# A change to a kernel

A Trainium2 kernel in raw Bass. Each change is traced through the code before it is run; then its result is given, and at the end why.

## The inputs

The reference program's inputs, by name, type and shape:

~~~text
x: float32 [16, 128, 512]
ctx_1024: float32 [16, 2048, 512]
L0_xattn_Wq: float32 [512, 512]
L0_xattn_bq: float32 [512]
L0_xattn_Wk: float32 [512, 32]
L0_xattn_bk: float32 [32]
L0_xattn_Wv: float32 [512, 32]
L0_xattn_bv: float32 [32]
L0_xattn_Wo: float32 [512, 512]
L0_xattn_bo: float32 [512]
L0_attn_Ww: float32 [512, 512]
L0_attn_Wr: float32 [512, 512]
L0_attn_decay: float32 [4]
L0_attn_log_alpha: float32 [4]
L0_ffn_Wg: float32 [512, 16]
L0_ffn_w1: float32 [16, 512, 2048]
L0_ffn_w2: float32 [16, 2048, 512]
~~~

## The kernel

This version passes the check below. Parts that the changes do not touch are left out, as marked.

~~~python
from contextlib import ExitStack
import numpy as np
import concourse.bass as bass
from concourse import mybir
F32, F32R, U32 = mybir.dt.float32, mybir.dt.float32r, mybir.dt.uint32
ALU, ACT, AX = mybir.AluOpType, mybir.ActivationFunctionType, mybir.AxisListType
P = 128
B, S, D = 16, 2048, 512
NH, HD = 16, 32
DC = D // P
KB = S // P
HG = NH // 4
DH = 4
CH = 64
E, F = 16, 2048
FT = F // P
CAP = (B * P + E - 1) // E
ROWS = E * CAP
EPS = 1e-5
SCALE = float(HD) ** -0.5
ROUTE = 2 * D + 2
C_IDENT, C_UPPER, C_PAIR, C_ONES, C_DUMP, C_LEVEL = range(6)
NCONST = C_LEVEL + 6
C_EXPO, C_EXPO_I = NCONST, NCONST + 1
NF, NHI, NL = 2, 4, 4
AT = {
    "turn_first": 13.7, "turn_pace": 2.25,
    "cxh": 0.4, "cxl": 0.7,
    "kv0": 1.1, "kv1": 1.5, "kvlow": 2.0, "kvs": 2.2, "kh": 2.2, "kl": 2.21,
    "v_turn": 1.2, "vh": 0.4, "vl": 0.6,
    "q_proj": 5.5, "q_split": 7.6, "q_turn": 9.8, "q_copy": 0.4,
    "max0": 51.6, "max0_pace": 0.6, "max": 0.5, "max_pace": 0.7, "max_after": 0.4,
    "exp": 0.2, "low": 0.6, "weigh": 2.4,
    "os": 0.1, "o_turn": 0.9, "normalise": 1.0,
    "post": 3.0, "post_pe": 0.45, "post_gap": 0.85,
}
UNITS = HG * KB
class Lane:
    def __init__(self, sem):
        self.sem, self.per, self.n = sem, None, 0
class Stage:
    def __init__(self, name, lanes, events, clock=0.0):
        self.name, self.lanes, self.events, self.t, self.steps = name, lanes, events, clock, []
    def at(self, t):
        assert t >= self.t - 1e-9, (self.name, self.t, t)
        self.t = t
    def step(self, eng, fn, name=None, after=(), lane=None, by=1):
        if name is not None and lane is None:
            lane = self.lanes[(self.name, eng)]
        if name is not None:
            lane.n += by
            assert name not in self.events, name
            self.events[name] = (lane, lane.n)
        self.steps.append((self.t, eng, fn, name is not None and (lane, by), tuple(after)))
    def stretch(self, end):
        self.steps = [(s[0] * end / self.t,) + s[1:] for s in self.steps]
    def dma(self, eng, fn, name, lane, after=()):
        self.step(eng, fn, name, after, lane, 16)
def issue(e, eng, parts, events, bases=None):
    merged = sorted(((s[0], n, j, s, b) for n, (st, b) in enumerate(parts)
                     for j, s in enumerate(st.steps)), key=lambda m: m[:3])
    for _, _, _, (_, on, fn, mark, after), b in merged:
        if on != eng:
            continue
        need = {}
        for a in after:
            name, ago = a if isinstance(a, tuple) else (a, 0)
            lane, k = events[name]
            if not isinstance(b, int) or b >= ago:
                off = b if isinstance(b, int) else b[1]
                need[lane] = max(need.get(lane, -10**6), (off - ago) * lane.per + k)
        for lane, n in need.items():
            if not isinstance(b, int):
                if lane not in bases:
                    bases[lane] = e.snap(b[0] * lane.per)
                n = bases[lane] + n
            e.wait_ge(lane.sem, n)
        ins = fn(e, b if isinstance(b, int) else b[0] + b[1])
        if mark:
            ins.then_inc(mark[0].sem, mark[1])
# ... lines 81 to 84 left out
def first_pipeline(nc, T, w1_first, w1_sems):
    with ExitStack() as ctx:
        def sb(name, shape, dt=F32):
            return ctx.enter_context(nc.sbuf_tensor(name, shape, dt))
        def lane(name):
            return Lane(ctx.enter_context(nc.semaphore(name)))
        bank = [ctx.enter_context(nc.psum_tensor(f"bank{i}", [P, 512], F32)) for i in range(8)]
        A_BANK, B_BANK, PV_BANK, T_BANK, KV_BANK, POST = bank[0:2], bank[2:4], bank[4], bank[5], bank[6], bank[7]
        cst = sb("cst", [P, NCONST, P])
        ident = cst[:, C_IDENT, :]
        iota = sb("iota", [P, E])
        wq, wo, ww, wr = (sb(n, [P, DC, D]) for n in ("wq", "wo", "ww", "wr"))
        wkv2 = sb("wkv2", [P, DC, 4 * HD], F32R)
        wg = sb("wg", [P, DC, E])
        bq, bo, bkv = sb("bq", [P, D]), sb("bo", [P, D]), sb("bkv", [2 * HD, 1])
        decay, lalpha = sb("decay", [P, DH]), sb("lalpha", [P, DH])
        logg, alpha, gamma = sb("logg", [P, DH]), sb("alpha", [P, DH]), sb("gamma", [P, DH])
        decT, decI = (sb(n, [P, DH, P]) for n in ("decT", "decI"))
        mhalf, eps = sb("mhalf", [P, DH]), sb("eps", [P, 1])
        pad_dve, pad_pool = sb("pad_dve", [P, 1]), sb("pad_pool", [P, 1])
        cx = [w1_first[:, c, :].rearrange("p (k d) -> p k d", k=4) for c in range(4)]
        cxh, cxl = sb("cxh", [P, DC, 512], F32R), sb("cxl", [P, DC, 512], F32R)
        kvlow, kvs = sb("kvlow", [2 * HD, 512]), sb("kvs", [P, 512])
        v3 = [sb(f"v3{i}", [P, KB, 2 * HD + 1], F32R) for i in range(2)]
        kT = [sb(f"kT{i}", [P, S], F32R) for i in range(2)]
        qT = [sb(f"qT{i}", [P, NH * P], F32R) for i in range(2)]
        xin, xnT, qf = sb("xin", [P, D]), sb("xnT", [P, DC, P]), sb("qf", [P, D])
        xn = xin
        q3 = sb("q3", [P, NH, 3 * HD])
# ... lines 114 to 123 left out
        xr, x1, xn2, x12, rk, V, Y, turned = (
            sb(n, [P, D]) for n in ("xr", "x1", "xn2", "x12", "rk", "V", "Y", "turned"))
        route = sb("route", [P, ROUTE])
        xn3, x2 = route[:, 0:D], route[:, D:2 * D]
        token = sb("token", [P, 1])
        XT, MT, X, IT, Vn = xr, x1, xn2, rk, Y
        oT1 = xn2T = oT2 = xn3T = turned
        wkv = V[:, 0:2 * HD * DC].rearrange("p (c n) -> p c n", c=DC)
        expo = Y[:, 0:2 * P].rearrange("p (k t) -> p k t", k=2)
# ... lines 133 to 137 left out
        before = sb("before", [P, E])
        sc = sb("sc", [P, 12])
        sidx = sb("sidx", [P, 1], U32)
        lanes = {(s, e): lane(f"{s}_{e}") for s in ("prep", "attn", "tail", "max", "post") for e in ("pe", "dve", "act", "pool")}
        L_ctx = [lane(f"ctx_in{c}") for c in range(4)]
        L_x, L_xr, L_x2, L_scat = lane("x_in"), lane("xr_in"), lane("x2_out"), lane("scatter_out")
        L_mrow = [lane(f"mrow_dma{g}") for g in range(HG)]
        ev = {}
        def aggregate(e, out, in_):
            e.memset(pad_dve[:], 0.0)
            return e.bn_aggr(out, in_)
        def scatter(e):
            e.tensor_tensor(pad_pool[:], mhalf[:, 0:1], mhalf[:, 0:1], ALU.mult)
            return e.indirect_dma_start(
                out=T["disp"][:], out_offset=bass.IndirectOffsetOnAxis(ap=sidx[:, 0:1], axis=0), in_=route[:],
                in_offset=None)
        def transposes(e, out, src, n=4, m=P):
            for j in range(n):
                i = e.transpose(out[0:m, j * P:(j + 1) * P], src(j), ident)
            return i
        def copy(on, e, out, in_):
            return e.copy(out, in_) if on == "act" else e.tensor_copy(out, in_)
        load = Stage("load", lanes, ev)
        for c in range(4):
            load.at(AT["turn_first"] + AT["turn_pace"] * (4 * c + 3) + 0.5)
            load.dma("sp", lambda e, b, c=c: e.dma_start(cx[c], T["ctx"][bass.ds(b, 1)].rearrange(
                "o (p c k) d -> c p (o k) d", c=4, k=4)[c]), f"ctx{c}", L_ctx[c],
                after=[(f"T{4 * c + 3}", 1)])
        def prep_steps(st, q):
            st.at(0.0)
            st.dma("sp", lambda e, b: e.dma_start(xin[:], T["x"][bass.ds(b, 1)].rearrange("o p d -> p (o d)")),
                   "x", L_x, after=[("xnTp", 1)])
            st.at(2.0)
            st.step("dve", lambda e, b: e.bn_stats(st1[:], xin[:]), "st1", ["x"])
            st.step("dve", lambda e, b: aggregate(e, mv1[:], st1[:]), "mv1", ["st1"])
            st.step("pool", lambda e, b: e.tensor_tensor(rs1[:, 0:1], mv1[:, 1:2], eps[:, 0:1], ALU.add), "ve1", ["mv1"])
# ... lines 174 to 176 left out
            st.step("dve", lambda e, b: e.tensor_scalar(xn[:], xin[:], mv1[:, 0:1], rs1[:, 1:2], ALU.subtract,
                                                        ALU.mult), "xn", ["mv1", "rs1", ("xnTp", 1)])
            st.at(4.5)
            st.step("pe", lambda e, b: transposes(e, T_BANK, lambda j: xn[:, j * P:(j + 1) * P]), "xnTp",
                    ["xn", ("vl3", 1)])
            st.at(5.0)
            st.step("act", lambda e, b: e.copy(xnT[:].rearrange("p c t -> p (c t)"), T_BANK[:]), "xnT",
                    ["xnTp"])
            for c in range(DC):
                st.at(AT["q_proj"] + 0.5 * c)
# ... lines 187 to 197 left out
                    "ql", ["qh0"])
            for g in range(HG):
                st.at(AT["q_turn"] + 0.95 * g)
                st.step("pe", lambda e, b, g=g: transposes(e, T_BANK, lambda j: q3[:, 4 * g + j, :], 4, 3 * HD),
                        f"qTp{g}", ["qh", "ql", "xnT" if g == 0 else f"qT{g - 1}"])
                st.at(AT["q_turn"] + 0.95 * g + AT["q_copy"])
                on = "act" if g % 2 else "dve"
                st.step(on, lambda e, b, g=g, on=on: copy(on, e, qT[q][0:3 * HD, g * 512:(g + 1) * 512], T_BANK[0:3 * HD, :]),
                        f"qT{g}", [f"qTp{g}", (f"B{UNITS - 1}", 2)])
            def turn_v(st, c, t):
                vb = T_BANK[:].rearrange("p (k n) -> p k n", k=4)[:, :, HD:2 * HD]
                vk = slice(4 * c, 4 * c + 4)
                st.at(t)
                st.step("pe", lambda e, b: transposes(e, T_BANK, lambda j: kvs[:, j * P:(j + 1) * P]), f"vTp{c}",
                        [f"kvs{c}", f"cxl{min(4 * c + 4, KB - 1)}"])
                st.at(t + AT["vh"])
                st.step("act", lambda e, b: e.copy(v3[q][:, vk, 0:HD], vb), f"vh{c}",
                        [f"vTp{c}", (f"PV{UNITS - 1}", 2)])
                st.at(t + AT["vl"])
                st.step("dve", lambda e, b: e.tensor_tensor(
                    v3[q][:, vk, HD:2 * HD], vb, v3[q][:, vk, 0:HD].bitcast(F32), ALU.subtract), f"vl{c}",
                    [f"vh{c}"])
            for k in range(KB):
                t = AT["turn_first"] + AT["turn_pace"] * k
                c, kk = divmod(k, 4)
                cols = slice(kk * P, (kk + 1) * P)
                bank3 = T_BANK[:].rearrange("p (c t) -> p c t", c=DC)
                if kk == 1 and c:
                    turn_v(st, c - 1, t - AT["turn_pace"] + AT["v_turn"])
                st.at(t)
                prev = "qT3" if k == 0 else (f"vl{c - 1}" if kk == 1 and c else f"cxl{k - 1}")
                st.step("pe", lambda e, b, c=c, kk=kk: transposes(
                    e, T_BANK, lambda j: cx[c][:, kk, j * P:(j + 1) * P]), f"T{k}", [f"ctx{c}", prev])
                st.at(t + AT["cxh"])
                st.step("act", lambda e, b, cols=cols, bank3=bank3: e.copy(cxh[:, :, cols], bank3), f"cxh{k}",
                        [f"T{k}"] + ([f"KVp{c - 1}" if c else ("KVp3", 1)] if kk == 0 else []))
# ... lines 234 to 236 left out
                if kk < 3:
                    continue
                def kv_proj(e, b, half):
                    for j in (2 * half, 2 * half + 1):
                        e.matmul(KV_BANK[:], wkv2[:, j, :], cxh[:, j, :], start=j == 0, stop=False)
# ... lines 242 to 325 left out
                    def weigh(st, g=g, k=k, u=u):
                        def f(e, b):
                            e.matmul(PV_BANK[0:2 * HD + 1, :], v3[q][:, k, :], ph[u % NHI][:], start=k == 0,
                                     stop=False)
                            return e.matmul(PV_BANK[0:2 * HD + 1, :], v3[q][:, k, :], pl[u % NL][:],
                                            start=False, stop=k == KB - 1)
                        w = [f"pl{u}"]
                        if k == 0:
                            w += [f"oN{g - 1}" if g else (f"oN{HG - 1}", 1), "vl3"]
                        st.step("pe", f, f"PV{u}", w)
# ... lines 336 to 519 left out
        pre, att_st, tail, post = {}, {}, {}, {}
        all_lanes = list(lanes.values()) + L_ctx + [L_x, L_xr, L_x2, L_scat] + L_mrow
        for q in (0, 1):
            names = ev if q == 0 else {}
            keep_n = [l.n for l in all_lanes]
            if q:
                for l in [l for l in all_lanes if l not in L_ctx]:
                    l.n = 0
            pre[q], post[q] = Stage("prep", lanes, names), Stage("post", lanes, names)
            prep_steps(pre[q], q)
            am, mx, tail[q] = (Stage(n, lanes, names) for n in ("attn", "max", "tail"))
            attn_steps(am, tail[q], q)
            att_st[q] = [am, mx]
# ... lines 533 to 536 left out
            if q:
                assert keep_n == [l.n for l in all_lanes]
        for l in all_lanes:
            l.per = l.n
        def parts(i, known):
            out = []
            for off, sts in ((2, lambda q: [load]), (1, lambda q: [pre[q]]), (0, lambda q: att_st[q]),
                             (-1, lambda q: [tail[q], post[q]])):
                if known is not None:
                    b = known + off
                    if not 0 <= b < B:
                        continue
                    out += [(s, b) for s in sts(b % 2)]
                else:
                    reg, d = i
                    out += [(s, (reg, d + off)) for s in sts((d + off) % 2)]
            return out
        s_w, s_c, s_setup, s_zero = (ctx.enter_context(nc.semaphore(n)) for n in
                                     ("w_in", "const_in", "setup_dve", "zero_out"))
        s_wq = ctx.enter_context(nc.semaphore("wq_in"))
        s_sp = ctx.enter_context(nc.semaphore("setup_pool"))
        s_sa = ctx.enter_context(nc.semaphore("setup_act"))
        SETUP = 2 + 2 * DH + 9
        def run(e, eng):
            for i in (-2, -1, 0, 1):
                if i == -1 and eng == "pe":
                    e.wait_ge(s_wq, 16)
                if i == 1 and eng in ("pe", "pool"):
                    e.wait_ge(s_w, 16 * 5)
                if i == 1 and eng in ("dve", "act", "pool"):
                    e.wait_ge(s_zero, 16 * (ROWS // P + 1))
                issue(e, eng, parts(None, i) + ([(clear, 0)] if i == 0 else []), ev)
            with e.Fori(2, B - 3, 2) as r:
                bases = {}
                for d in (0, 1):
                    issue(e, eng, parts((r, d), None), ev, bases)
            for i in (B - 2, B - 1, B):
                issue(e, eng, parts(None, i), ev)
                if i == B - 2 and eng == "sp":
                    lane, k = ev[f"T{KB - 1}"]
                    e.wait_ge(lane.sem, (B - 1) * lane.per + k)
                    for j in (0, 1):
                        load_w1(e, T, w1_first, 0, j).then_inc(w1_sems[j], 16)
        block = ctx.enter_context(nc.Block())
        clear = Stage("clear", lanes, ev)
        for n in range(ROWS // P + 1):
            clear.at(3.0 * n + 2.0)
            clear.step("act", lambda e, b, n=n: e.dma_start(T["disp"][n * P:(n + 1) * P, :], route[:]).then_inc(
                s_zero, 16))
        def weight(e, dst, src, sem):
            e.dma_start(dst, T[src].rearrange("(c p) n -> p c n", p=P)).then_inc(sem, 16)
        @block.sync
        def _(e):
            weight(e, wkv[:, :, 0:HD], "Wk", s_c)
            weight(e, wkv[:, :, HD:2 * HD], "Wv", s_c)
            e.dma_start(cst[:], T["consts"][:, 0:NCONST, :]).then_inc(s_c, 16)
            e.dma_start(expo, T["consts"][:, C_EXPO:C_EXPO + 2, :]).then_inc(s_c, 16)
            for dst, src in ((iota[:], "iota"), (decay[:], "decay"), (lalpha[:], "log_alpha"), (bq[:], "bq"),
                             (bkv[0:HD, :], "bk"), (bkv[HD:2 * HD, :], "bv")):
                e.dma_start(dst, T[src]).then_inc(s_c, 16)
            run(e, "sp")
            for l in all_lanes:
                if l.per:
                    e.wait_ge(l.sem, B * l.per)
        @block.gpsimd
        def _(e):
            e.memset(route[:, 0:ROUTE - 1], 0.0).then_inc(s_sp, 1)
            e.memset(route[:, ROUTE - 1:ROUTE], 1.0).then_inc(s_sp, 1)
            e.memset(mhalf[:], -0.5).then_inc(s_sp, 1)
            e.memset(eps[:], EPS).then_inc(s_sp, 1)
            e.memset(before[:], 0.0).then_inc(s_sp, 1)
            e.memset(rkT[:, :, 0:1], 0.0).then_inc(s_sp, 1)
            e.wait_ge(s_sp, 6)
            e.wait_ge(s_c, 160)
            e.wait_ge(s_setup, SETUP)
            run(e, "pool")
        @block.scalar
        def _(e):
            weight(e, wq[:], "Wq", s_wq)
            for dst, src in ((wo, "Wo"), (ww, "WwT"), (wr, "WrT"), (wg, "Wg")):
                weight(e, dst[:], src, s_w)
            e.dma_start(bo[:], T["bo"]).then_inc(s_w, 16)
            e.wait_ge(s_c, 160)
            e.activation(logg[:], decay[:], ACT.Exp, scale=-1.0).then_inc(s_sa, 1)
            e.activation(alpha[:], lalpha[:], ACT.Exp).then_inc(s_sa, 1)
            e.wait_ge(s_setup, 2)
            e.wait_ge(s_sp, 2)
            e.activation(logg[:], logg[:], ACT.Ln).then_inc(s_sa, 1)
            e.wait_ge(s_sa, 3)
            e.activation(gamma[:], logg[:], ACT.Exp).then_inc(s_sa, 1)
            for n, dst in enumerate((decT, decI)):
                for h in range(DH):
                    e.activation(dst[:, h, :], expo[:, n, :], ACT.Exp, scale=logg[:, h:h + 1]).then_inc(s_sa, 1)
            e.wait_ge(s_setup, SETUP)
            run(e, "act")
        @block.vector
        def _(e):
            n = [0]
            def own(ins):
                n[0] += 1
                ins.then_inc(s_setup, 1)
                e.wait_ge(s_setup, n[0])
            e.wait_ge(s_sa, 2)
            own(e.tensor_scalar(logg[:], logg[:], 1.0, None, ALU.add))
            own(e.reciprocal(logg[:], logg[:]))
            e.wait_ge(s_sa, 4 + 2 * DH)
            for h in range(DH):
                own(e.tensor_tensor(decT[:, h, :], decT[:, h, :], cst[:, C_UPPER, :], ALU.mult))
                own(e.scalar_tensor_tensor(decI[:, h, :], decI[:, h, :], alpha[:, h:h + 1], cst[:, C_UPPER, :],
                                           ALU.mult, ALU.mult))
            own(e.tensor_scalar(token[:], cst[:, C_DUMP, 0:1], float(-ROWS), None, ALU.add))
            own(e.tensor_copy(wkv2[:, :, 0:2 * HD], wkv))
            own(e.tensor_tensor(wkv2[:, :, 2 * HD:4 * HD], wkv, wkv2[:, :, 0:2 * HD].bitcast(F32), ALU.subtract))
            for q in (0, 1):
                own(e.memset(v3[q][:, :, 2 * HD:2 * HD + 1].bitcast(F32), 1.0))
            own(e.memset(kvs[2 * HD:P, :], 0.0))
            for q in (0, 1):
                own(e.memset(kT[q][3 * HD:3 * HD + 1, :].bitcast(F32), 1.0))
            own(e.tensor_scalar(bq[:], bq[:], SCALE, None, ALU.mult))
            assert n[0] == SETUP
            e.wait_ge(s_sp, 6)
            run(e, "dve")
        @block.tensor
        def _(e):
            e.wait_ge(s_setup, SETUP)
            e.wait_ge(s_sp, 6)
            run(e, "pe")
def second_pipeline(nc, T, w1_first, w1_sems):
    with ExitStack() as ctx:
        def sb(name, shape, dt=F32):
            return ctx.enter_context(nc.sbuf_tensor(name, shape, dt))
        def lane(name):
            return Lane(ctx.enter_context(nc.semaphore(name)))
        bank = [ctx.enter_context(nc.psum_tensor(f"ebank{i}", [P, 512], F32)) for i in range(8)]
        T_BANK, H_BANK, Y_BANK = bank[0], bank[1:5], bank[5:7]
        w1 = [w1_first, sb("w11", [P, DC, F])]
        w2 = [sb(f"w2{i}", [P, FT, D]) for i in range(2)]
        dis = [sb(f"dis{i}", [P, ROUTE]) for i in range(2)]
        index = [sb(f"index{i}", [P, 1], U32) for i in range(2)]
        pad = sb("pad", [P, 2])
        dT = [sb(f"dT{i}", [P, DC, P]) for i in range(2)]
        hT = [sb(f"hT{i}", [P, 4 * P]) for i in range(4)]
        eo = [sb(f"eo{i}", [P, D]) for i in range(2)]
        ident = sb("eident", [P, P])
        lanes = {("expert", e): lane(f"expert_{e}") for e in ("pe", "dve", "act", "pool")}
        L_w1 = [[Lane(s) for s in w1_sems], [lane(f"w1_in1{j}") for j in range(2)]]
        L_w2 = [[lane(f"w2_in{i}{j}") for j in range(2)] for i in range(2)]
        L_d, L_y = [lane(f"rows_in{i}") for i in range(2)], [lane(f"rows_out{i}") for i in range(2)]
        s_pad = ctx.enter_context(nc.semaphore("pad_set"))
        s_id = ctx.enter_context(nc.semaphore("ident_in"))
        ev, load, comp = {}, {}, {}
        for q in (0, 1):
            names = ev
            ld = Stage("load", lanes, names)
            cp = Stage("expert", lanes, names if q == 0 else {})
            if q:
                for l in lanes.values():
                    l.per, l.n = l.n, 0
# ... lines 695 to 704 left out
                    w2[q][:, 8 * j:8 * j + 8, :], T["w2"][bass.ds(b, 1)].rearrange(
                        "o (h c p) m -> h p (o c) m", p=P, h=2)[j]), f"w2{q}{j}", L_w2[q][j],
                    after=[(f"Y{2 * j + 1}", 2)])
            def turn(e, b, q=q):
                for c in range(DC):
                    i = e.transpose(T_BANK[:, c * P:(c + 1) * P], dis[q][:, c * P:(c + 1) * P], ident[:])
                return i
            cp.at(0.0)
            cp.step("pe", turn, "dTp", [f"rows{q}", ("dT", 1)])
            cp.step("dve", lambda e, b, q=q: e.tensor_copy(dT[q][:].rearrange("p c t -> p (c t)"), T_BANK[:]), "dT",
                    ["dTp", ("H3", 2)])
            def up(e, b, g, q):
                for f in range(4):
                    for c in range(DC):
                        i = e.matmul(H_BANK[g][:, f * P:(f + 1) * P],
                                     w1[q][:, c, (4 * g + f) * P:(4 * g + f + 1) * P], dT[q][:, c, :],
                                     start=c == 0, stop=c == DC - 1)
                return i
            def down(e, b, g, q):
                for f in range(4):
                    i = e.matmul(Y_BANK[q][:], hT[g][:, f * P:(f + 1) * P], w2[q][:, 4 * g + f, :],
                                 start=g == 0 and f == 0, stop=g == 3 and f == 3)
                return i
            for g in range(4):
                cp.at(1.0 + g)
                cp.step("pe", lambda e, b, g=g, q=q: up(e, b, g, q), f"H{g}",
                        [f"w1{q}{g // 2}", "dT", (f"relu{g}", 1)])
                if g % 2:
                    cp.step("act", lambda e, b, g=g: e.activation(hT[g][:], H_BANK[g][:], ACT.Relu), f"relu{g}",
                            [f"H{g}", (f"Y{g}", 1)])
                else:
                    cp.step("dve", lambda e, b, g=g: e.tensor_scalar(hT[g][:], H_BANK[g][:], 0.0, None, ALU.max),
                            f"relu{g}", [f"H{g}", (f"Y{g}", 1)])
                if g:
                    cp.step("pe", lambda e, b, g=g - 1, q=q: down(e, b, g, q), f"Y{g - 1}",
                            [f"relu{g - 1}", f"w2{q}{(g - 1) // 2}"] + ([("eo", 2)] if g == 1 else []))
            cp.at(5.0)
            cp.step("pe", lambda e, b, q=q: down(e, b, 3, q), "Y3", ["relu3", f"w2{q}1"])
            cp.step("dve", lambda e, b, q=q: e.tensor_copy(index[q][:], dis[q][:, ROUTE - 1:ROUTE].bitcast(U32)),
                    "index", [f"rows{q}", (f"out{q}", 2)])
            cp.step("dve", lambda e, b, q=q: e.scalar_tensor_tensor(
# ... lines 746 to 752 left out
                    out_offset=bass.IndirectOffsetOnAxis(ap=index[q][:, 0:1], axis=0), in_=eo[q][:],
                    in_offset=None, bounds_check=B * P - 1, oob_is_err=False)
            cp.dma("pool", lambda e, b, f=scatter: f(e), f"out{q}", L_y[q])
            for n, v in cp.events.items():
                ev.setdefault(n, v)
            load[q], comp[q] = ld, cp
        for (_, l) in lanes.items():
            assert l.per == l.n
        halves = L_d + L_y + [l for x in L_w1 + L_w2 for l in x]
# ... lines 762 to 765 left out
                ev[n] = (l, 16 - 8 * int(n[-1 if l in L_d + L_y else -2]))
        def run(e, eng):
            def parts(r, i):
                b = [(load, i + 1), (comp, i)]
                if r is None:
                    return [(s[n % 2], n) for s, n in b if 0 <= n < E]
                return [(s[n % 2], (r, n)) for s, n in b]
            late = Stage("load", lanes, ev)
            late.steps = [s for s in load[0].steps if s[3][0] not in L_w1[0]]
            issue(e, eng, [(late, 0)], ev)
            for i in (0, 1):
                issue(e, eng, parts(None, i), ev)
            with e.Fori(2, E - 3, 2) as r:
                bases = {}
                for d in (0, 1):
                    issue(e, eng, parts(r, d), ev, bases)
            for i in (E - 2, E - 1):
                issue(e, eng, parts(None, i), ev)
        block = ctx.enter_context(nc.Block())
        @block.sync
        def _(e):
            e.dma_start(ident[:], T["consts"][:, C_IDENT, :]).then_inc(s_id, 16)
            run(e, "sp")
            for l in list(lanes.values()) + halves:
                if l.per:
                    e.wait_ge(l.sem, E * l.per)
        @block.tensor
        def _(e):
            e.wait_ge(s_id, 16)
            run(e, "pe")
        @block.gpsimd
        def _(e):
            e.memset(pad[:], 0.0).then_inc(s_pad, 1)
            e.wait_ge(s_pad, 1)
            run(e, "pool")
        @block.scalar
        def _(e):
            run(e, "act")
        @block.vector
        def _(e):
            run(e, "dve")
def program(nc, T):
    with ExitStack() as ctx:
        w1_first = ctx.enter_context(nc.sbuf_tensor("w1_first", [P, DC, F], F32))
        w1_sems = [ctx.enter_context(nc.semaphore(f"w1_in0{j}")) for j in range(2)]
# ... lines 811 to 816 left out
    same = r // CH == q // CH
# ... lines 818 to 827 left out
def kernel(**inputs):
# ... lines 829 to 832 left out
    def rows(v):
        return np.ascontiguousarray(np.broadcast_to(v[None, :], (P, v.shape[0])))
# ... lines 835 to 843 left out
    T = {k: nc.dram_tensor(f"in_{k}", v.shape, F32, kind="ExternalInput").ap() for k, v in arrays.items()}
    T["out"] = nc.dram_tensor("out", (B, P, D), F32, kind="ExternalOutput").ap()
    T["disp"] = nc.dram_tensor("dispatched", (ROWS + P, ROUTE), F32, kind="Internal").ap()
# ... lines 847 to 850 left out
~~~

## The check

Each version is built for the chip and then run in the instruction-level simulator with its race detector on. The run must end, and the outputs must be finite and agree with the reference within bounds. A version can fail by a data race, a semaphore race, a deadlock, NaN or inf, wrong values, a read of memory that it has not written, or a refusal by the build. The simulator fills memory that was never written with NaN and refuses most reads of bytes that still belong to an earlier tile.

## Change 1, to the kernel above

~~~diff
--- before.py
+++ after.py
@@ -24,14 +24,15 @@
 C_EXPO, C_EXPO_I = NCONST, NCONST + 1
 NF, NHI, NL = 2, 4, 4
 AT = {
-    "turn_first": 13.7, "turn_pace": 2.25,
+    "norm": 2.0, "turn_first": 13.7, "turn_pace": 2.25,
     "cxh": 0.4, "cxl": 0.7,
-    "kv0": 1.1, "kv1": 1.5, "kvlow": 2.0, "kvs": 2.2, "kh": 2.2, "kl": 2.21,
-    "v_turn": 1.2, "vh": 0.4, "vl": 0.6,
+    "kv0": 1.1, "kv1": 1.82, "kvlow": 2.0, "kvs": 2.2, "kh": 2.2, "kl": 2.21,
+    "v_turn": 1.2, "vh": 0.29, "vl": 0.6,
     "q_proj": 5.5, "q_split": 7.6, "q_turn": 9.8, "q_copy": 0.4,
-    "max0": 51.6, "max0_pace": 0.6, "max": 0.5, "max_pace": 0.7, "max_after": 0.4,
+    "max0": 51.6, "max0_pace": 0.6, "max": 0.48, "max_pace": 0.7, "max_after": 0.6,
     "exp": 0.2, "low": 0.6, "weigh": 2.4,
     "os": 0.1, "o_turn": 0.9, "normalise": 1.0,
+    "rows_turn": 4.0, "w2_split": 0.5, "relu": 0.5,
     "post": 3.0, "post_pe": 0.45, "post_gap": 0.85,
 }
 UNITS = HG * KB
@@ -98,7 +99,7 @@
         wg = sb("wg", [P, DC, E])
         bq, bo, bkv = sb("bq", [P, D]), sb("bo", [P, D]), sb("bkv", [2 * HD, 1])
         decay, lalpha = sb("decay", [P, DH]), sb("lalpha", [P, DH])
-        logg, alpha, gamma = sb("logg", [P, DH]), sb("alpha", [P, DH]), sb("gamma", [P, DH])
+        logg, alpha = sb("logg", [P, DH]), sb("alpha", [P, DH])
         decT, decI = (sb(n, [P, DH, P]) for n in ("decT", "decI"))
         mhalf, eps = sb("mhalf", [P, DH]), sb("eps", [P, 1])
         pad_dve, pad_pool = sb("pad_dve", [P, 1]), sb("pad_pool", [P, 1])
@@ -158,16 +159,22 @@
         def copy(on, e, out, in_):
             return e.copy(out, in_) if on == "act" else e.tensor_copy(out, in_)
         load = Stage("load", lanes, ev)
+        load.at(8.0)
+        load.dma("sp", lambda e, b: e.dma_start(xin[:], T["x"][bass.ds(b, 1)].rearrange("o p d -> p (o d)")),
+                 "x", L_x, after=[("xnTp", 1)])
         for c in range(4):
             load.at(AT["turn_first"] + AT["turn_pace"] * (4 * c + 3) + 0.5)
             load.dma("sp", lambda e, b, c=c: e.dma_start(cx[c], T["ctx"][bass.ds(b, 1)].rearrange(
                 "o (p c k) d -> c p (o k) d", c=4, k=4)[c]), f"ctx{c}", L_ctx[c],
                 after=[(f"T{4 * c + 3}", 1)])
-        def prep_steps(st, q):
+        def prep_steps(st, q, banks):
+            uses = []
+            def turn_bank(reader):
+                n = len(uses)
+                uses.append(reader)
+                return banks[n % len(banks)], uses[n - len(banks)] if n >= len(banks) else ("vl3", 1)
             st.at(0.0)
-            st.dma("sp", lambda e, b: e.dma_start(xin[:], T["x"][bass.ds(b, 1)].rearrange("o p d -> p (o d)")),
-                   "x", L_x, after=[("xnTp", 1)])
-            st.at(2.0)
+            st.at(AT["norm"])
             st.step("dve", lambda e, b: e.bn_stats(st1[:], xin[:]), "st1", ["x"])
             st.step("dve", lambda e, b: aggregate(e, mv1[:], st1[:]), "mv1", ["st1"])
             st.step("pool", lambda e, b: e.tensor_tensor(rs1[:, 0:1], mv1[:, 1:2], eps[:, 0:1], ALU.add), "ve1", ["mv1"])
@@ -177,10 +184,11 @@
             st.step("dve", lambda e, b: e.tensor_scalar(xn[:], xin[:], mv1[:, 0:1], rs1[:, 1:2], ALU.subtract,
                                                         ALU.mult), "xn", ["mv1", "rs1", ("xnTp", 1)])
             st.at(4.5)
-            st.step("pe", lambda e, b: transposes(e, T_BANK, lambda j: xn[:, j * P:(j + 1) * P]), "xnTp",
-                    ["xn", ("vl3", 1)])
+            bank, prev = turn_bank("xnT")
+            st.step("pe", lambda e, b, bank=bank: transposes(e, bank, lambda j: xn[:, j * P:(j + 1) * P]), "xnTp",
+                    ["xn", prev])
             st.at(5.0)
-            st.step("act", lambda e, b: e.copy(xnT[:].rearrange("p c t -> p (c t)"), T_BANK[:]), "xnT",
+            st.step("act", lambda e, b, bank=bank: e.copy(xnT[:].rearrange("p c t -> p (c t)"), bank[:]), "xnT",
                     ["xnTp"])
             for c in range(DC):
                 st.at(AT["q_proj"] + 0.5 * c)
@@ -198,18 +206,21 @@
                     "ql", ["qh0"])
             for g in range(HG):
                 st.at(AT["q_turn"] + 0.95 * g)
-                st.step("pe", lambda e, b, g=g: transposes(e, T_BANK, lambda j: q3[:, 4 * g + j, :], 4, 3 * HD),
-                        f"qTp{g}", ["qh", "ql", "xnT" if g == 0 else f"qT{g - 1}"])
+                bank, prev = turn_bank(f"qT{g}")
+                st.step("pe", lambda e, b, g=g, bank=bank: transposes(e, bank, lambda j: q3[:, 4 * g + j, :], 4, 3 * HD),
+                        f"qTp{g}", ["qh", "ql", prev])
                 st.at(AT["q_turn"] + 0.95 * g + AT["q_copy"])
                 on = "act" if g % 2 else "dve"
-                st.step(on, lambda e, b, g=g, on=on: copy(on, e, qT[q][0:3 * HD, g * 512:(g + 1) * 512], T_BANK[0:3 * HD, :]),
+                st.step(on, lambda e, b, g=g, on=on, bank=bank: copy(
+                    on, e, qT[q][0:3 * HD, g * 512:(g + 1) * 512], bank[0:3 * HD, :]),
                         f"qT{g}", [f"qTp{g}", (f"B{UNITS - 1}", 2)])
             def turn_v(st, c, t):
-                vb = T_BANK[:].rearrange("p (k n) -> p k n", k=4)[:, :, HD:2 * HD]
+                bank, prev = turn_bank(f"vl{c}")
+                vb = bank[:].rearrange("p (k n) -> p k n", k=4)[:, :, HD:2 * HD]
                 vk = slice(4 * c, 4 * c + 4)
                 st.at(t)
-                st.step("pe", lambda e, b: transposes(e, T_BANK, lambda j: kvs[:, j * P:(j + 1) * P]), f"vTp{c}",
-                        [f"kvs{c}", f"cxl{min(4 * c + 4, KB - 1)}"])
+                st.step("pe", lambda e, b: transposes(e, bank, lambda j: kvs[:, j * P:(j + 1) * P]), f"vTp{c}",
+                        [f"kvs{c}", prev])
                 st.at(t + AT["vh"])
                 st.step("act", lambda e, b: e.copy(v3[q][:, vk, 0:HD], vb), f"vh{c}",
                         [f"vTp{c}", (f"PV{UNITS - 1}", 2)])
@@ -221,13 +232,13 @@
                 t = AT["turn_first"] + AT["turn_pace"] * k
                 c, kk = divmod(k, 4)
                 cols = slice(kk * P, (kk + 1) * P)
-                bank3 = T_BANK[:].rearrange("p (c t) -> p c t", c=DC)
                 if kk == 1 and c:
                     turn_v(st, c - 1, t - AT["turn_pace"] + AT["v_turn"])
                 st.at(t)
-                prev = "qT3" if k == 0 else (f"vl{c - 1}" if kk == 1 and c else f"cxl{k - 1}")
-                st.step("pe", lambda e, b, c=c, kk=kk: transposes(
-                    e, T_BANK, lambda j: cx[c][:, kk, j * P:(j + 1) * P]), f"T{k}", [f"ctx{c}", prev])
+                bank, prev = turn_bank(f"cxl{k}")
+                bank3 = bank[:].rearrange("p (c t) -> p c t", c=DC)
+                st.step("pe", lambda e, b, c=c, kk=kk, bank=bank: transposes(
+                    e, bank, lambda j: cx[c][:, kk, j * P:(j + 1) * P]), f"T{k}", [f"ctx{c}", prev])
                 st.at(t + AT["cxh"])
                 st.step("act", lambda e, b, cols=cols, bank3=bank3: e.copy(cxh[:, :, cols], bank3), f"cxh{k}",
                         [f"T{k}"] + ([f"KVp{c - 1}" if c else ("KVp3", 1)] if kk == 0 else []))
@@ -523,10 +534,10 @@
             names = ev if q == 0 else {}
             keep_n = [l.n for l in all_lanes]
             if q:
-                for l in [l for l in all_lanes if l not in L_ctx]:
+                for l in [l for l in all_lanes if l not in L_ctx + [L_x]]:
                     l.n = 0
             pre[q], post[q] = Stage("prep", lanes, names), Stage("post", lanes, names)
-            prep_steps(pre[q], q)
+            prep_steps(pre[q], q, [T_BANK])
             am, mx, tail[q] = (Stage(n, lanes, names) for n in ("attn", "max", "tail"))
             attn_steps(am, tail[q], q)
             att_st[q] = [am, mx]
@@ -537,7 +548,10 @@
             if q:
                 assert keep_n == [l.n for l in all_lanes]
         for l in all_lanes:
-            l.per = l.n
+            l.per, l.n = l.n, 0
+        pre_first = Stage("prep", lanes, {})
+        prep_steps(pre_first, 0, [T_BANK, *B_BANK, PV_BANK])
+        assert all(l.n in (0, l.per) for l in all_lanes)
         def parts(i, known):
             out = []
             for off, sts in ((2, lambda q: [load]), (1, lambda q: [pre[q]]), (0, lambda q: att_st[q]),
@@ -546,26 +560,27 @@
                     b = known + off
                     if not 0 <= b < B:
                         continue
-                    out += [(s, b) for s in sts(b % 2)]
+                    out += [(pre_first if (off, b) == (1, 0) else s, b) for s in sts(b % 2)]
                 else:
                     reg, d = i
                     out += [(s, (reg, d + off)) for s in sts((d + off) % 2)]
             return out
-        s_w, s_c, s_setup, s_zero = (ctx.enter_context(nc.semaphore(n)) for n in
-                                     ("w_in", "const_in", "setup_dve", "zero_out"))
-        s_wq = ctx.enter_context(nc.semaphore("wq_in"))
-        s_sp = ctx.enter_context(nc.semaphore("setup_pool"))
-        s_sa = ctx.enter_context(nc.semaphore("setup_act"))
-        SETUP = 2 + 2 * DH + 9
+        s_first, s_w, s_c, s_setup, s_zero, s_wq, s_sp = (ctx.enter_context(nc.semaphore(n)) for n in (
+            "first_in", "w_in", "const_in", "setup_dve", "zero_out", "wq_in", "setup_pool"))
+        SETUP = 7
         def run(e, eng):
             for i in (-2, -1, 0, 1):
                 if i == -1 and eng == "pe":
                     e.wait_ge(s_wq, 16)
-                if i == 1 and eng in ("pe", "pool"):
+                if i == 0 and eng in ("act", "dve"):
+                    e.wait_ge(s_c, 16 * 5)
+                if i == 1:
                     e.wait_ge(s_w, 16 * 5)
-                if i == 1 and eng in ("dve", "act", "pool"):
+                    e.wait_ge(s_c, 16 * 5)
+                    for l in decay_lanes.values():
+                        e.wait_ge(l.sem, l.n)
                     e.wait_ge(s_zero, 16 * (ROWS // P + 1))
-                issue(e, eng, parts(None, i) + ([(clear, 0)] if i == 0 else []), ev)
+                issue(e, eng, parts(None, i) + ([(clear, 0), (decays, 0)] if i == 0 else []), ev)
             with e.Fori(2, B - 3, 2) as r:
                 bases = {}
                 for d in (0, 1):
@@ -578,22 +593,49 @@
                     for j in (0, 1):
                         load_w1(e, T, w1_first, 0, j).then_inc(w1_sems[j], 16)
         block = ctx.enter_context(nc.Block())
+        def weight(e, dst, src, sem):
+            return e.dma_start(dst, T[src].rearrange("(c p) n -> p c n", p=P)).then_inc(sem, 16)
         clear = Stage("clear", lanes, ev)
+        clear.at(1.0)
+        for dst, src in ((wo, "Wo"), (ww, "WwT"), (wr, "WrT"), (wg, "Wg")):
+            clear.step("act", lambda e, b, dst=dst, src=src: weight(e, dst[:], src, s_w))
+        clear.step("act", lambda e, b: e.dma_start(bo[:], T["bo"]).then_inc(s_w, 16))
         for n in range(ROWS // P + 1):
             clear.at(3.0 * n + 2.0)
             clear.step("act", lambda e, b, n=n: e.dma_start(T["disp"][n * P:(n + 1) * P, :], route[:]).then_inc(
                 s_zero, 16))
-        def weight(e, dst, src, sem):
-            e.dma_start(dst, T[src].rearrange("(c p) n -> p c n", p=P)).then_inc(sem, 16)
+        decay_lanes = {("decays", e): lane(f"decays_{e}") for e in ("act", "dve")}
+        decays = Stage("decays", decay_lanes, ev)
+        decays.at(20.0)
+        decays.step("act", lambda e, b: e.activation(logg[:], decay[:], ACT.Exp, scale=-1.0), "g_exp")
+        decays.step("act", lambda e, b: e.activation(alpha[:], lalpha[:], ACT.Exp), "alpha")
+        decays.step("dve", lambda e, b: e.tensor_scalar(logg[:], logg[:], 1.0, None, ALU.add), "g_add", ["g_exp"])
+        decays.step("dve", lambda e, b: e.reciprocal(logg[:], logg[:]), "gamma", ["g_add"])
+        decays.at(21.5)
+        decays.step("act", lambda e, b: e.activation(logg[:], logg[:], ACT.Ln), "logg", ["gamma"])
+        decays.step("dve", lambda e, b: e.tensor_scalar(token[:], cst[:, C_DUMP, 0:1], float(-ROWS), None, ALU.add),
+                    "token_first")
+        for h in range(DH):
+            decays.at(23.0 + 2 * h)
+            decays.step("act", lambda e, b, h=h: e.activation(decT[:, h, :], expo[:, 0, :], ACT.Exp,
+                                                              scale=logg[:, h:h + 1]), f"decT{h}", ["logg"])
+            decays.step("act", lambda e, b, h=h: e.activation(decI[:, h, :], expo[:, 1, :], ACT.Exp,
+                                                              scale=logg[:, h:h + 1]), f"decI{h}", ["logg"])
+            decays.at(24.0 + 2 * h)
+            decays.step("dve", lambda e, b, h=h: e.tensor_tensor(decT[:, h, :], decT[:, h, :], cst[:, C_UPPER, :],
+                                                                 ALU.mult), f"decT_cut{h}", [f"decT{h}"])
+            decays.step("dve", lambda e, b, h=h: e.scalar_tensor_tensor(
+                decI[:, h, :], decI[:, h, :], alpha[:, h:h + 1], cst[:, C_UPPER, :], ALU.mult, ALU.mult),
+                f"decI_cut{h}", [f"decI{h}", "alpha"])
+        for l in decay_lanes.values():
+            l.per = l.n
         @block.sync
         def _(e):
-            weight(e, wkv[:, :, 0:HD], "Wk", s_c)
-            weight(e, wkv[:, :, HD:2 * HD], "Wv", s_c)
-            e.dma_start(cst[:], T["consts"][:, 0:NCONST, :]).then_inc(s_c, 16)
-            e.dma_start(expo, T["consts"][:, C_EXPO:C_EXPO + 2, :]).then_inc(s_c, 16)
-            for dst, src in ((iota[:], "iota"), (decay[:], "decay"), (lalpha[:], "log_alpha"), (bq[:], "bq"),
-                             (bkv[0:HD, :], "bk"), (bkv[HD:2 * HD, :], "bv")):
-                e.dma_start(dst, T[src]).then_inc(s_c, 16)
+            weight(e, wkv[:, :, 0:HD], "Wk", s_first)
+            weight(e, wkv[:, :, HD:2 * HD], "Wv", s_first)
+            for dst, src in ((ident, T["consts"][:, C_IDENT, :]), (bq[:], T["bq"]), (bkv[0:HD, :], T["bk"]),
+                             (bkv[HD:2 * HD, :], T["bv"])):
+                e.dma_start(dst, src).then_inc(s_first, 16)
             run(e, "sp")
             for l in all_lanes:
                 if l.per:
@@ -607,27 +649,17 @@
             e.memset(before[:], 0.0).then_inc(s_sp, 1)
             e.memset(rkT[:, :, 0:1], 0.0).then_inc(s_sp, 1)
             e.wait_ge(s_sp, 6)
-            e.wait_ge(s_c, 160)
-            e.wait_ge(s_setup, SETUP)
+            e.memset(kvs[2 * HD:P, :], 0.0).then_inc(s_sp, 1)
+            e.wait_ge(s_sp, 7)
             run(e, "pool")
         @block.scalar
         def _(e):
             weight(e, wq[:], "Wq", s_wq)
-            for dst, src in ((wo, "Wo"), (ww, "WwT"), (wr, "WrT"), (wg, "Wg")):
-                weight(e, dst[:], src, s_w)
-            e.dma_start(bo[:], T["bo"]).then_inc(s_w, 16)
-            e.wait_ge(s_c, 160)
-            e.activation(logg[:], decay[:], ACT.Exp, scale=-1.0).then_inc(s_sa, 1)
-            e.activation(alpha[:], lalpha[:], ACT.Exp).then_inc(s_sa, 1)
-            e.wait_ge(s_setup, 2)
-            e.wait_ge(s_sp, 2)
-            e.activation(logg[:], logg[:], ACT.Ln).then_inc(s_sa, 1)
-            e.wait_ge(s_sa, 3)
-            e.activation(gamma[:], logg[:], ACT.Exp).then_inc(s_sa, 1)
-            for n, dst in enumerate((decT, decI)):
-                for h in range(DH):
-                    e.activation(dst[:, h, :], expo[:, n, :], ACT.Exp, scale=logg[:, h:h + 1]).then_inc(s_sa, 1)
-            e.wait_ge(s_setup, SETUP)
+            for dst, src in ((cst[:, C_UPPER:NCONST, :], T["consts"][:, C_UPPER:NCONST, :]),
+                             (expo, T["consts"][:, C_EXPO:C_EXPO + 2, :]), (iota[:], T["iota"]),
+                             (decay[:], T["decay"]), (lalpha[:], T["log_alpha"])):
+                e.dma_start(dst, src).then_inc(s_c, 16)
+            e.wait_ge(s_sp, 7)
             run(e, "act")
         @block.vector
         def _(e):
@@ -636,30 +668,21 @@
                 n[0] += 1
                 ins.then_inc(s_setup, 1)
                 e.wait_ge(s_setup, n[0])
-            e.wait_ge(s_sa, 2)
-            own(e.tensor_scalar(logg[:], logg[:], 1.0, None, ALU.add))
-            own(e.reciprocal(logg[:], logg[:]))
-            e.wait_ge(s_sa, 4 + 2 * DH)
-            for h in range(DH):
-                own(e.tensor_tensor(decT[:, h, :], decT[:, h, :], cst[:, C_UPPER, :], ALU.mult))
-                own(e.scalar_tensor_tensor(decI[:, h, :], decI[:, h, :], alpha[:, h:h + 1], cst[:, C_UPPER, :],
-                                           ALU.mult, ALU.mult))
-            own(e.tensor_scalar(token[:], cst[:, C_DUMP, 0:1], float(-ROWS), None, ALU.add))
+            for q in (0, 1):
+                own(e.memset(v3[q][:, :, 2 * HD:2 * HD + 1].bitcast(F32), 1.0))
+            for q in (0, 1):
+                own(e.memset(kT[q][3 * HD:3 * HD + 1, :].bitcast(F32), 1.0))
+            e.wait_ge(s_first, 16 * 6)
+            own(e.tensor_scalar(bq[:], bq[:], SCALE, None, ALU.mult))
             own(e.tensor_copy(wkv2[:, :, 0:2 * HD], wkv))
             own(e.tensor_tensor(wkv2[:, :, 2 * HD:4 * HD], wkv, wkv2[:, :, 0:2 * HD].bitcast(F32), ALU.subtract))
-            for q in (0, 1):
-                own(e.memset(v3[q][:, :, 2 * HD:2 * HD + 1].bitcast(F32), 1.0))
-            own(e.memset(kvs[2 * HD:P, :], 0.0))
-            for q in (0, 1):
-                own(e.memset(kT[q][3 * HD:3 * HD + 1, :].bitcast(F32), 1.0))
-            own(e.tensor_scalar(bq[:], bq[:], SCALE, None, ALU.mult))
             assert n[0] == SETUP
-            e.wait_ge(s_sp, 6)
+            e.wait_ge(s_sp, 7)
             run(e, "dve")
         @block.tensor
         def _(e):
             e.wait_ge(s_setup, SETUP)
-            e.wait_ge(s_sp, 6)
+            e.wait_ge(s_sp, 7)
             run(e, "pe")
 def second_pipeline(nc, T, w1_first, w1_sems):
     with ExitStack() as ctx:
@@ -675,20 +698,25 @@
         index = [sb(f"index{i}", [P, 1], U32) for i in range(2)]
         pad = sb("pad", [P, 2])
         dT = [sb(f"dT{i}", [P, DC, P]) for i in range(2)]
-        hT = [sb(f"hT{i}", [P, 4 * P]) for i in range(4)]
+        hh = [sb(f"hh{i}", [P, 4 * P], F32R) for i in range(2)]
+        hl = [sb(f"hl{i}", [P, 4 * P], F32R) for i in range(2)]
+        w2h, w2l = ([sb(f"{n}{i}", [P, 4, D], F32R) for i in range(m)] for n, m in (("w2h", 4), ("w2l", 2)))
         eo = [sb(f"eo{i}", [P, D]) for i in range(2)]
         ident = sb("eident", [P, P])
-        lanes = {("expert", e): lane(f"expert_{e}") for e in ("pe", "dve", "act", "pool")}
+        lanes = {(s, e): lane(f"{s}_{e}") for s, e in (
+            ("turn", "pe"), ("turn", "dve"), ("split", "act"), ("split", "dve"), ("split", "pool"),
+            ("expert", "pe"), ("expert", "dve"), ("expert", "act"), ("expert", "pool"))}
         L_w1 = [[Lane(s) for s in w1_sems], [lane(f"w1_in1{j}") for j in range(2)]]
         L_w2 = [[lane(f"w2_in{i}{j}") for j in range(2)] for i in range(2)]
         L_d, L_y = [lane(f"rows_in{i}") for i in range(2)], [lane(f"rows_out{i}") for i in range(2)]
         s_pad = ctx.enter_context(nc.semaphore("pad_set"))
         s_id = ctx.enter_context(nc.semaphore("ident_in"))
-        ev, load, comp = {}, {}, {}
+        ev, load, turn, comp = {}, {}, {}, {}
         for q in (0, 1):
             names = ev
             ld = Stage("load", lanes, names)
-            cp = Stage("expert", lanes, names if q == 0 else {})
+            mine = names if q == 0 else {}
+            cp, tn, sp = Stage("expert", lanes, mine), Stage("turn", lanes, mine), Stage("split", lanes, mine)
             if q:
                 for l in lanes.values():
                     l.per, l.n = l.n, 0
@@ -705,14 +733,24 @@
                     w2[q][:, 8 * j:8 * j + 8, :], T["w2"][bass.ds(b, 1)].rearrange(
                         "o (h c p) m -> h p (o c) m", p=P, h=2)[j]), f"w2{q}{j}", L_w2[q][j],
                     after=[(f"Y{2 * j + 1}", 2)])
-            def turn(e, b, q=q):
+            def turn_rows(e, b, q=q):
                 for c in range(DC):
                     i = e.transpose(T_BANK[:, c * P:(c + 1) * P], dis[q][:, c * P:(c + 1) * P], ident[:])
                 return i
-            cp.at(0.0)
-            cp.step("pe", turn, "dTp", [f"rows{q}", ("dT", 1)])
-            cp.step("dve", lambda e, b, q=q: e.tensor_copy(dT[q][:].rearrange("p c t -> p (c t)"), T_BANK[:]), "dT",
+            tn.at(AT["rows_turn"])
+            tn.step("pe", turn_rows, "dTp", [f"rows{q}", ("dT", 1)])
+            tn.step("dve", lambda e, b, q=q: e.tensor_copy(dT[q][:].rearrange("p c t -> p (c t)"), T_BANK[:]), "dT",
                     ["dTp", ("H3", 2)])
+            for g in range(4):
+                sp.at(AT["w2_split"] + g)
+                sp.step("act", lambda e, b, q=q, g=g: e.copy(w2h[g][:], w2[q][:, 4 * g:4 * g + 4, :]), f"w2h{g}",
+                        [f"w2{q}{g // 2}", (f"Y{g}", 1)])
+                for half, on in enumerate(("dve", "pool")):
+                    to = slice(2 * half, 2 * half + 2)
+                    sp.step(on, lambda e, b, q=q, g=g, to=to, half=half: e.tensor_tensor(
+                        w2l[g % 2][:, to, :], w2[q][:, 4 * g + 2 * half:4 * g + 2 * half + 2, :],
+                        w2h[g][:, to, :].bitcast(F32), ALU.subtract), f"w2l{g}{half}",
+                        [f"w2h{g}", f"Y{g - 2}" if g > 1 else (f"Y{g + 2}", 1)])
             def up(e, b, g, q):
                 for f in range(4):
                     for c in range(DC):
@@ -722,24 +760,28 @@
                 return i
             def down(e, b, g, q):
                 for f in range(4):
-                    i = e.matmul(Y_BANK[q][:], hT[g][:, f * P:(f + 1) * P], w2[q][:, 4 * g + f, :],
-                                 start=g == 0 and f == 0, stop=g == 3 and f == 3)
+                    part, k = slice(f * P, (f + 1) * P), 4 * g + f
+                    e.matmul(Y_BANK[q][:], hh[g % 2][:, part], w2h[g][:, f, :], start=k == 0, stop=False)
+                    e.matmul(Y_BANK[q][:], hh[g % 2][:, part], w2l[g % 2][:, f, :], start=False, stop=False)
+                    i = e.matmul(Y_BANK[q][:], hl[g % 2][:, part], w2h[g][:, f, :], start=False, stop=k == FT - 1)
                 return i
+            def weigh(g, cp=cp, down=down, q=q):
+                cp.step("pe", lambda e, b: down(e, b, g, q), f"Y{g}",
+                        [f"hl{g}", f"w2l{g}0", f"w2l{g}1"] + ([("eo", 2)] if g == 0 else []))
             for g in range(4):
                 cp.at(1.0 + g)
                 cp.step("pe", lambda e, b, g=g, q=q: up(e, b, g, q), f"H{g}",
-                        [f"w1{q}{g // 2}", "dT", (f"relu{g}", 1)])
-                if g % 2:
-                    cp.step("act", lambda e, b, g=g: e.activation(hT[g][:], H_BANK[g][:], ACT.Relu), f"relu{g}",
-                            [f"H{g}", (f"Y{g}", 1)])
-                else:
-                    cp.step("dve", lambda e, b, g=g: e.tensor_scalar(hT[g][:], H_BANK[g][:], 0.0, None, ALU.max),
-                            f"relu{g}", [f"H{g}", (f"Y{g}", 1)])
+                        [f"w1{q}{g // 2}", "dT", (f"hl{g}", 1)])
                 if g:
-                    cp.step("pe", lambda e, b, g=g - 1, q=q: down(e, b, g, q), f"Y{g - 1}",
-                            [f"relu{g - 1}", f"w2{q}{(g - 1) // 2}"] + ([("eo", 2)] if g == 1 else []))
+                    weigh(g - 1)
+                cp.at(1.0 + g + AT["relu"])
+                cp.step("act", lambda e, b, g=g: e.activation(hh[g % 2][:], H_BANK[g][:], ACT.Relu), f"hh{g}",
+                        [f"H{g}", f"Y{g - 2}" if g > 1 else (f"Y{g + 2}", 1)])
+                cp.step("dve", lambda e, b, g=g: e.scalar_tensor_tensor(
+                    hl[g % 2][:], H_BANK[g][:], 0.0, hh[g % 2][:].bitcast(F32), ALU.max, ALU.subtract), f"hl{g}",
+                    [f"hh{g}"])
             cp.at(5.0)
-            cp.step("pe", lambda e, b, q=q: down(e, b, 3, q), "Y3", ["relu3", f"w2{q}1"])
+            weigh(3)
             cp.step("dve", lambda e, b, q=q: e.tensor_copy(index[q][:], dis[q][:, ROUTE - 1:ROUTE].bitcast(U32)),
                     "index", [f"rows{q}", (f"out{q}", 2)])
             cp.step("dve", lambda e, b, q=q: e.scalar_tensor_tensor(
@@ -753,9 +795,9 @@
                     out_offset=bass.IndirectOffsetOnAxis(ap=index[q][:, 0:1], axis=0), in_=eo[q][:],
                     in_offset=None, bounds_check=B * P - 1, oob_is_err=False)
             cp.dma("pool", lambda e, b, f=scatter: f(e), f"out{q}", L_y[q])
-            for n, v in cp.events.items():
+            for n, v in mine.items():
                 ev.setdefault(n, v)
-            load[q], comp[q] = ld, cp
+            load[q], turn[q], comp[q] = [ld], [tn], [cp, sp]
         for (_, l) in lanes.items():
             assert l.per == l.n
         halves = L_d + L_y + [l for x in L_w1 + L_w2 for l in x]
@@ -766,13 +808,13 @@
                 ev[n] = (l, 16 - 8 * int(n[-1 if l in L_d + L_y else -2]))
         def run(e, eng):
             def parts(r, i):
-                b = [(load, i + 1), (comp, i)]
+                b = [(load, i + 1), (turn, i + 1), (comp, i)]
                 if r is None:
-                    return [(s[n % 2], n) for s, n in b if 0 <= n < E]
-                return [(s[n % 2], (r, n)) for s, n in b]
+                    return [(s, n) for st, n in b if 0 <= n < E for s in st[n % 2]]
+                return [(s, (r, n)) for st, n in b for s in st[n % 2]]
             late = Stage("load", lanes, ev)
-            late.steps = [s for s in load[0].steps if s[3][0] not in L_w1[0]]
-            issue(e, eng, [(late, 0)], ev)
+            late.steps = [s for s in load[0][0].steps if s[3][0] not in L_w1[0]]
+            issue(e, eng, [(late, 0), (turn[0][0], 0)], ev)
             for i in (0, 1):
                 issue(e, eng, parts(None, i), ev)
             with e.Fori(2, E - 3, 2) as r:
~~~

### Trace

1. The hunks in order.
- `AT`: new timing keys. `kv1` 1.5→1.82, `vh`, `max` and `max_after` moved.
- `gamma` tile removed.
- The `x` DMA moves from prep to `load`, at 8.0, lane `L_x`.
- `prep_steps` takes `banks`; `turn_bank` picks the transpose bank and the reader to wait for (xnT, qT, v, ctx turns).
- `L_x` is not reset for q=1. Counters go to 0, then `pre_first` is built with `[T_BANK, *B_BANK, PV_BANK]`.
- Setup: `s_first`, `SETUP = 7`, waits at i=0 and i=1, stages `clear` and `decays`, and DMAs split between sync and scalar. The `kvs` memset goes to gpsimd.
- Second pipeline: `hh`, `hl`, `w2h`, `w2l` in F32R replace `hT`. Stages `turn` and `split` are new, and `down` has three matmuls per f.

2. `x` load. Is it ordered around the in-place `xn = xin`? In iteration i, load has b=i+2 and waits `("xnTp", 1)`, the turn of batch i+1, which prep issues at 4.5 in the same iteration; the DMA stands at 8.0. i=-2: b=0, no wait. i=-1: b=1 waits xnTp of 0. i=13: b=15; i=14 would be b=16 and is skipped. `st1` of b waits L_x ≥ 16(b+1). Only one x DMA is in flight, because the next needs xnTp, which needs xn. `keep_n` holds 16 for L_x and the q=1 pass leaves it at 16, so the assert holds. The final wait is 16·16, matching 16 loads.

3. `turn_bank` with one bank. n=0 gives `("vl3", 1)`, otherwise the previous user. qTp0 waits xnT, T0 waits qT3, vTp0 waits cxl4 (it is registered between T4 and T5), T5 waits vl0. These equal the removed expressions.

4. `pre_first`, four banks, b=0 only. Users: 0 xnT in T, 1 qT0 in B0, 2 qT1 in B1, 3 qT2 in PV, 4 qT3 in T (waits xnT), 5 cxl0 in B0 (waits qT0), 9 cxl4 in B0, 10 vl0 in B1 (waits cxl1), 21 cxl13 in B0, 22 cxl14 in B1, 23 cxl15 in PV, 24 vl3 in T. Each overwrite waits for the last reader of its own bank. The `cxl` and `vl` readers themselves follow the scalar reads `cxh` and `vh`. Event counts are those of prep, since the same steps are traced, and the assert over `l.per` agrees.
Can attention of batch 0 write B or PV while prep still reads? The KV projection consumes all of cxh and cxl, so the tensor engine has to pass cxl15 before KVp3, and cxl13 and cxl14 have smaller counts on the same lane. PV of k=0 also names `vl3`. The exact KV waits are left out. Batch 1's xnTp waits vl3 of batch 0 for T_BANK.
`bank` and `bank3` are bound as defaults in the printed lambdas, and inside `turn_v` they are locals of the call. The line for `cxl` is left out, so its binding cannot be read.

5. Timings. Within a group: cxl 0.7, kv0 1.1, kv1 1.82, kvlow 2.0, kvs 2.2, next turn 2.25: monotone. v: 1.2, 1.49, 1.8. The `max` lines are left out, and their order is not guessed.

6. Setup waits. `s_first`: Wk, Wv, ident, bq and two halves of bkv are six DMAs, 96, matching `16 * 6`. `s_c`: five DMAs, 80. `own` calls: 2 + 2 + 1 + 2 = 7 = SETUP. `s_sp`: six memsets plus `kvs`, 7. Tensor waits s_setup 7 and s_sp 7, so ident, wkv2, the ones rows and kvs are written. Scalar waits only s_sp, but its reads of KV_BANK follow projections by the tensor engine, which follow s_setup. `route` is ready for the clearing DMAs through s_sp. Gpsimd loses s_c and s_setup until i=1; its printed prep step uses mhalf/eps, its own. Whether gpsimd or tensor reads a later constant of `cst` in attention at i=0 is left out.

7. `decays` at i=0. Scalar lane: g_exp 1, alpha 2, logg 3, then decT0 4, decI0 5 and so on to 11. Vector lane: g_add 1, gamma 2, token_first 3, cuts 4 to 11. Each in-place update of logg waits for the previous one, same-engine reads included: g_add→gamma on vector, logg→decT on scalar. decI_cut waits decI and alpha. Both engines passed s_c 80 before i=0, covering decay, lalpha, expo and C_UPPER.
`expo` lies in Y and now lives to about time 30 of i=0. Are Y or decT touched then? tail and post for b=-1 are skipped, and at i=1 every engine waits both decay lanes. `wkv` in V is consumed in setup. Attention's own buffers are left out, though Y appears in the post group.
`gamma` was only written in the printed lines; an unseen reader cannot be excluded.
At i=1 every engine also waits s_w 80 (five DMAs) and s_zero 17·16, all issued by scalar at i=0 without a wait on anything later.

8. Second pipeline space in bytes per partition. w1 65536, w2 65536, dis 2·4104 = 8208, index and pad 16, dT 4096, hh and hl 8192, w2h 4·8192 = 32768, w2l 16384, eo 4096, ident 512: total 205344. The Trainium skill gives about 208 KiB usable, 212992. About 7.5 KiB remain.

9. Split. `w2h{g}` has four buffers and waits (Y g, 1). `w2l{g}` waits w2h g and Y{g-2}, or the previous expert's Y{g+2}: w2l2 stands at 2.5 and Y0 at 2.0; w2l3 at 3.5 and Y1 at 3.0. Vector and gpsimd write halves 0:2 and 2:4, disjoint. All operands of the gpsimd op are in SBUF, legal since gpsimd has no PSUM access. Is w2[q] reloaded under a split reader? The load waits Y{2j+1} of b-2; Y1 waits w2l10 and w2l11, each after w2h1, with g=0 earlier on those lanes. Closed.

10. Hidden part. hh g at 1.5+g waits H g and Y{g-2}: hh2 at 3.5, Y0 at 2. hl follows hh, reading one PSUM tensor plus SBUF; scalar has finished with that bank by then. H g of the next expert waits hl g. Y{g} waits hl g and both w2l halves. `start` is true only at k=0 and `stop` at k=15; Y_BANK[q] reuse waits (eo, 2). Both operands are F32R, written as F32R by their producers. hi·hi + hi·lo + lo·hi drops only lo·lo.

11. Row turn one expert early. b=0 is issued beside `late`; i=0..14 issue 1..15, so 16 in all, matching E·per. dTp of i+1 waits rows of i+1, whose load is issued in iteration i by sync. The lines for rows are left out, but the printed w2 load waits ago 2, an older iteration. dT waits H3 of i-1, the former user of dT[q]. T_BANK waits (dT, 1). At time 4.0 dTp precedes H3 on tensor; neither needs the other. In `mine`, q=1 only adds `out1`; `w2h0` and `w2l00` do not collide with `w200`. The closure in `weigh` binds g and q.

12. Weighing. No printed line leaves an access unordered, a count unmet or a buffer unwritten. The riskiest new access is prep of batch 0 in B_BANK and PV_BANK ahead of attention; the chain through cxl15 closes it, with PV also held by `"vl3"`. Residual risk sits in left-out attention lines (cst readers on tensor or gpsimd at i=0, the moved `max` times). The forecast is a pass.

Verdict before the run: it passes the check (chance of passing: 80 in 100).

### Result

The version passed the check.

## Why change 1 passed

A near version failed with a data race:

~~~text
RaceCondition: Serialization hazard (Pool instruction with Q7 core 4 writing SBUF partitions 64-79 then Pool instruction with Q7 core 0 writing SBUF partitions 64-79): the earlier instruction is Pool instruction #10 and engine Pool is only synchronized with Pool instructions through #4 when the current instruction issues; two Q7 cores both reading, or both writing, the same 16 SBUF partitions at the same time can corrupt data and hang the Pool engine (seen on trn2 hardware). Make the Pool engine wait for the earlier instruction's completion before it issues the current one.
Earlier instruction:
[cut]
~~~

From that version to this one:

~~~diff
--- before.py
+++ after.py
@@ -649,4 +649,5 @@
             e.memset(before[:], 0.0).then_inc(s_sp, 1)
             e.memset(rkT[:, :, 0:1], 0.0).then_inc(s_sp, 1)
+            e.wait_ge(s_sp, 6)
             e.memset(kvs[2 * HD:P, :], 0.0).then_inc(s_sp, 1)
             e.wait_ge(s_sp, 7)
~~~

Change 1 could most easily have broken at the `kvs` clear that it moves from the vector engine to gpsimd. Six gpsimd memsets come first, such as `e.memset(route[:, 0:ROUTE - 1], 0.0)`, and those with all 128 partitions start at partition 0, so Q7 core 4 writes partitions 64-79. `e.memset(kvs[2 * HD:P, :], 0.0)` starts at 2 * 32 = 64. The cores are counted from the operand's start partition, so core 0 writes partitions 64-79 there.

The near version lacked only `e.wait_ge(s_sp, 6)` between the two. Its message names this shape: core 4 writing 64-79, then core 0 writing 64-79, with Pool synchronized only through #4 while the earlier instruction is #10. The instructions themselves are cut, but the added wait alone removes the fault and only the `kvs` memset follows it before `e.wait_ge(s_sp, 7)`, so the pair is one of the six memsets, then the `kvs` one.

The deciding rule comes from the message: two Q7 cores must not both write the same 16 partitions at once, even in different buffers. The Trainium skill's GPSIMD page adds that consecutive Pool instructions are not a barrier between cores. Each memset adds 1, so `s_sp` reaches 6 only when all six are complete. `e.wait_ge(s_sp, 7)` then holds later Pool work. In the kernel before the change, the clear ran on the vector engine, outside this hazard.

The trace in hindsight. No step found the deciding point. Step 6 counted "six memsets plus `kvs`, 7" correctly, but never asked why 6 is awaited before the `kvs` memset that starts at partition 64.

Step 6 is false where it says "Gpsimd loses s_c and s_setup until i=1". At i=1 the code waits on `s_w`, `s_c`, the decay lanes and `s_zero`, and gpsimd has no direct wait on `s_setup` after the change.

Steps 4, 5, 6, 7 and 11 rest partly on left-out lines: the KV waits, the `max` times, readers of `cst` and `gamma`, and the row loads. The pass settles those doubts for the build and simulator only; the chip is not run.

To carry over. When a change moves a memset of an upper partition range onto gpsimd, map Q7 cores from each operand's start partition and check for a completion wait or an explicit drain between Pool instructions whose maps put different cores both reading, or both writing, the same 16 partitions, even if the buffers differ.
